# Reordered prologue of the cross-attention: first key/value projection split into two halves, V initialisation moved to GpSimd, second layer norm and loads rescheduled

A Trainium2 kernel in raw Bass, reviewed for correctness before it was run.

## The reference

~~~python
import numpy as np
import jax
import jax.numpy as jnp
def _softmax(x, axis=-1):
    return jax.nn.softmax(x, axis=axis)
def _gelu(x):
    return jax.nn.gelu(x, approximate=True)
def _silu(x):
    return jax.nn.silu(x)
def _sigmoid(x):
    return jax.nn.sigmoid(x)
def _layernorm(x, axis=-1, eps=1e-05):
    m = jnp.mean(x, axis=axis, keepdims=True)
    v = jnp.var(x, axis=axis, keepdims=True)
    return (x - m) / jnp.sqrt(v + eps)
def _scatter_add(tgt, idx, src, axis=0):
    return tgt.at[idx].add(src)
def _segment_sum(src, seg, n):
    return jax.ops.segment_sum(src, seg, n)
kernel_name = 'mk_perceiver_d1_seqx_r4_761e1c'
def setup_inputs(seed: int=0):
    np.random.seed(seed)
    _w = jnp.asarray
    def _rec_inputs():
        import jax
        import jax.numpy as jnp
        _rk = jax.random.key(seed)
        x = -0.0002928 + 1 * jax.random.normal(jax.random.fold_in(_rk, 1), (2, 256, 256), jnp.float32)
        _lenS = 256 - jax.random.randint(jax.random.fold_in(_rk, 7), (2,), 0, max(1, 256 // 4) + 1, jnp.int32)
        _lenS2 = 4096 - jax.random.randint(jax.random.fold_in(_rk, 8), (2,), 0, max(1, 4096 // 4) + 1, jnp.int32)
        _ctx_1024P = jax.random.normal(jax.random.fold_in(_rk, 11), (2, 16, 256), jnp.float32)
        _ctx_1024c = jax.random.dirichlet(jax.random.fold_in(_rk, 511), 0.3 * jnp.ones((16,), jnp.float32), (2, 4096))
        _ctx_1024t = jnp.einsum('bsk,bkd->bsd', _ctx_1024c, _ctx_1024P)
        _ctx_1024t = _ctx_1024t * jax.lax.rsqrt(jnp.mean(jnp.square(_ctx_1024t)) + 1e-12) * 0.953939
        ctx_1024 = -1.39393e-06 + 0.999914 * (_ctx_1024t + 0.3 * jax.random.normal(jax.random.fold_in(_rk, 611), (2, 4096, 256), jnp.float32))
        return (x, ctx_1024)
    x, ctx_1024 = _rec_inputs()
    def _L0_xattn_setup():
        import jax, jax.numpy as jnp
        import numpy as np
        D_MODEL = 256
        N_HEAD = 16
        D_HEAD = D_MODEL // N_HEAD
        key = jax.random.key(seed)
        ks = jax.random.split(key, 6)
        B, L, M = (2, 512, 512)
        q = jax.random.normal(ks[0], (B, L, D_MODEL), dtype=jnp.float32)
        kv = jax.random.normal(ks[1], (B, L, D_MODEL), dtype=jnp.float32)
        mem = jax.random.normal(ks[2], (B, M, D_MODEL), dtype=jnp.float32)
        s = 1.0 / np.sqrt(D_MODEL)
        w_q = jax.random.normal(ks[3], (D_MODEL, D_MODEL), dtype=jnp.float32) * s
        w_kv = jax.random.normal(ks[4], (D_MODEL, 2 * D_HEAD), dtype=jnp.float32) * s
        w_concat = jax.random.normal(ks[5], (D_MODEL, D_MODEL), dtype=jnp.float32) * s
        return {'q': q, 'kv': kv, 'mem': mem, 'w_q': w_q, 'w_kv': w_kv, 'w_concat': w_concat}
    _L0_xattn_all = _L0_xattn_setup()
    _L0_xattn_in = {k: v for k, v in _L0_xattn_all.items() if k in ('w_q', 'w_kv', 'w_concat')}
    del _L0_xattn_all
    def _L0_attn_setup():
        import jax, jax.numpy as jnp
        import numpy as np
        N, L, D_IN, H, HD, D_OUT = (4, 512, 256, 16, 64, 256)
        DIM = H * HD
        key = jax.random.key(seed)
        ks = jax.random.split(key, 5)
        s_in = 1.0 / np.sqrt(D_IN)
        s_d = 1.0 / np.sqrt(DIM)
        return {'data': jax.random.normal(ks[0], (N, L, D_IN), jnp.float32), 'W_qkv': jax.random.uniform(ks[1], (D_IN, 3 * DIM), jnp.float32, -s_in, s_in), 'b_qkv': jax.random.uniform(ks[2], (3 * DIM,), jnp.float32, -s_in, s_in), 'W_out': jax.random.uniform(ks[3], (DIM, D_OUT), jnp.float32, -s_d, s_d), 'b_out': jax.random.uniform(ks[4], (D_OUT,), jnp.float32, -s_d, s_d)}
    _L0_attn_all = _L0_attn_setup()
    _L0_attn_in = {k: v for k, v in _L0_attn_all.items() if k in ('W_qkv', 'b_qkv', 'W_out', 'b_out')}
    del _L0_attn_all
    def _L0_ffn_setup():
        import jax, jax.numpy as jnp
        import numpy as np
        E = 16
        K = 4
        NG = 4
        TG = 2
        SCALE = 2.5
        NORM_TOPK = True
        H = 256
        I = 128
        SH_I = I * 2
        B, S = (2, 512)
        key = jax.random.key(seed)
        ks = jax.random.split(key, 9)
        def w(k, shape, fan_in):
            return jax.random.normal(k, shape, jnp.float32) * (1.0 / np.sqrt(fan_in))
        return {'hidden_states': jax.random.normal(ks[0], (B, S, H), jnp.float32), 'gate_w': w(ks[1], (E, H), H), 'gate_bias': jnp.zeros((E,), jnp.float32), 'Wg': w(ks[2], (E, I, H), H), 'Wu': w(ks[3], (E, I, H), H), 'Wd': w(ks[4], (E, H, I), I), 'Ws_g': w(ks[5], (SH_I, H), H), 'Ws_u': w(ks[6], (SH_I, H), H), 'Ws_d': w(ks[7], (H, SH_I), SH_I)}
    _L0_ffn_all = _L0_ffn_setup()
    _L0_ffn_in = {k: v for k, v in _L0_ffn_all.items() if k in ('gate_w', 'gate_bias', 'Wg', 'Wu', 'Wd', 'Ws_g', 'Ws_u', 'Ws_d')}
    del _L0_ffn_all
    return {'x': x, 'ctx_1024': ctx_1024, 'L0_xattn_w_q': _L0_xattn_in['w_q'], 'L0_xattn_w_kv': _L0_xattn_in['w_kv'], 'L0_xattn_w_concat': _L0_xattn_in['w_concat'], 'L0_attn_W_qkv': _L0_attn_in['W_qkv'], 'L0_attn_b_qkv': _L0_attn_in['b_qkv'], 'L0_attn_W_out': _L0_attn_in['W_out'], 'L0_attn_b_out': _L0_attn_in['b_out'], 'L0_ffn_gate_w': _L0_ffn_in['gate_w'], 'L0_ffn_gate_bias': _L0_ffn_in['gate_bias'], 'L0_ffn_Wg': _L0_ffn_in['Wg'], 'L0_ffn_Wu': _L0_ffn_in['Wu'], 'L0_ffn_Wd': _L0_ffn_in['Wd'], 'L0_ffn_Ws_g': _L0_ffn_in['Ws_g'], 'L0_ffn_Ws_u': _L0_ffn_in['Ws_u'], 'L0_ffn_Ws_d': _L0_ffn_in['Ws_d']}
def reference(x, ctx_1024, L0_xattn_w_q, L0_xattn_w_kv, L0_xattn_w_concat, L0_attn_W_qkv, L0_attn_b_qkv, L0_attn_W_out, L0_attn_b_out, L0_ffn_gate_w, L0_ffn_gate_bias, L0_ffn_Wg, L0_ffn_Wu, L0_ffn_Wd, L0_ffn_Ws_g, L0_ffn_Ws_u, L0_ffn_Ws_d):
    import jax
    import jax.numpy as jnp
    def _L0_xattn_ref(q, kv, mem, w_q, w_kv, w_concat):
        import jax, jax.numpy as jnp
        import numpy as np
        D_MODEL = 256
        N_HEAD = 16
        D_HEAD = D_MODEL // N_HEAD
        B, L, D = q.shape
        c = jnp.concatenate([mem, kv], axis=1)
        qh = (q @ w_q).reshape(B, L, N_HEAD, D_HEAD).transpose(0, 2, 1, 3)
        kvp = c @ w_kv
        k, v = (kvp[..., :D_HEAD], kvp[..., D_HEAD:])
        attn_score = jnp.einsum('bhid,bjd->bhij', qh, k) / np.sqrt(D_HEAD)
        attn_prob = jax.nn.softmax(attn_score, axis=-1)
        out = jnp.einsum('bhij,bjd->bhid', attn_prob, v)
        out = out.transpose(0, 2, 1, 3).reshape(B, L, D)
        return out @ w_concat
    def _L0_attn_ref(data, W_qkv, b_qkv, W_out, b_out):
        import jax, jax.numpy as jnp
        import numpy as np
        N, L, D_IN, H, HD, D_OUT = (4, 512, 256, 16, 64, 256)
        DIM = H * HD
        n, l = (data.shape[0], data.shape[1])
        qkv = data @ W_qkv + b_qkv
        q = qkv[:, :, :DIM].reshape(n, l, H, HD)
        k = qkv[:, :, DIM:2 * DIM].reshape(n, l, H, HD)
        v = qkv[:, :, 2 * DIM:].reshape(n, l, H, HD)
        scores = jnp.einsum('nqhd,nkhd->nhqk', q, k)
        attention = jax.nn.softmax(scores / jnp.sqrt(jnp.float32(HD)), axis=3)
        out = jnp.einsum('nhql,nlhd->nqhd', attention, v).reshape(n, l, DIM)
        return out @ W_out + b_out
    def _L0_ffn_ref(hidden_states, gate_w, gate_bias, Wg, Wu, Wd, Ws_g, Ws_u, Ws_d):
        import jax, jax.numpy as jnp
        import numpy as np
        E = 16
        K = 4
        NG = 4
        TG = 2
        SCALE = 2.5
        NORM_TOPK = True
        H = 256
        I = 128
        SH_I = I * 2
        B, S = (2, 512)
        x = hidden_states
        b, s, h = x.shape
        n = b * s
        xf = x.reshape(n, h)
        logits = xf @ gate_w.T
        scores = jax.nn.sigmoid(logits)
        sfc = scores + gate_bias
        epg = E // NG
        grp = sfc.reshape(n, NG, epg)
        g_scores = jax.lax.top_k(grp, 2)[0].sum(-1)
        _, gidx = jax.lax.top_k(g_scores, TG)
        gmask = jax.nn.one_hot(gidx, NG, dtype=sfc.dtype).sum(1)
        emask = jnp.repeat(gmask, epg, axis=1)
        masked = jnp.where(emask > 0, sfc, -jnp.inf)
        _, topk_idx = jax.lax.top_k(masked, K)
        topk_w = jnp.take_along_axis(scores, topk_idx, axis=1)
        if K > 1 and NORM_TOPK:
            topk_w = topk_w / (topk_w.sum(-1, keepdims=True) + 1e-20)
        topk_w = topk_w * SCALE
        cw = (jax.nn.one_hot(topk_idx, E, dtype=topk_w.dtype) * topk_w[..., None]).sum(1)
        hg = jnp.einsum('nh,eih->nei', xf, Wg)
        hu = jnp.einsum('nh,eih->nei', xf, Wu)
        act = jax.nn.silu(hg) * hu
        y = jnp.einsum('nei,ne,ehi->nh', act, cw, Wd)
        shared = jax.nn.silu(xf @ Ws_g.T) * (xf @ Ws_u.T) @ Ws_d.T
        y = y + shared
        return (x + y.reshape(b, s, h)).astype(hidden_states.dtype)
    x = x + _L0_xattn_ref(_layernorm(x, axis=-1), ctx_1024, ctx_1024, L0_xattn_w_q, L0_xattn_w_kv, L0_xattn_w_concat)
    x = x + _L0_attn_ref(_layernorm(x, axis=-1), L0_attn_W_qkv, L0_attn_b_qkv, L0_attn_W_out, L0_attn_b_out)
    x = x + _L0_ffn_ref(_layernorm(x, axis=-1), L0_ffn_gate_w, L0_ffn_gate_bias, L0_ffn_Wg, L0_ffn_Wu, L0_ffn_Wd, L0_ffn_Ws_g, L0_ffn_Ws_u, L0_ffn_Ws_d)
    return x
_drawn_inputs = setup_inputs
def setup_inputs(seed=0):
    import zlib
    import numpy as np
    out = dict(_drawn_inputs(seed))
    spreads = {'L0_ffn_gate_bias': (0.0, 0.1)}
    factors = {}
    for name, (base, spread) in spreads.items():
        noise = np.random.default_rng([zlib.crc32(name.encode()), seed]).standard_normal(out[name].shape)
        drawn = base * np.exp(spread * noise) if base else spread * noise
        out[name] = jnp.asarray(drawn.astype(out[name].dtype))
    for name, factor in factors.items():
        out[name] = (out[name] * factor).astype(out[name].dtype)
    return out
~~~

## The kernel before

This version passed the check below.

Parts that the change does not touch are left out, as marked.

~~~python
from contextlib import ExitStack
import numpy as np
import concourse.bass as bass
from concourse import mybir
ALU = mybir.AluOpType
ACT = mybir.ActivationFunctionType
AX = mybir.AxisListType.X
F32 = mybir.dt.float32
BF16 = mybir.dt.bfloat16
I32 = mybir.dt.int32
F32R = mybir.dt.float32r
P = 128
B, L, D = 2, 256, 256
S = 4096
T = B * L // P
KD = D // P
XH, XD = 16, 16
KT = S // P
CW = 512
NCH = XH * L // CW
NBLK = CW // P
QUADS = KT // 4
VW = 32
AH, AD = 16, 64
DIM = AH * AD
NPAIR = AH // 2
AQ = KD * 2 * P
VG = 512
NCYC = NPAIR * B
E, I = 16, 128
NE = 2 + E
EU = KD * 2 * P
NG, TG, TOPK = 4, 2, 4
EPS = 1e-5
RSQRT_MAGIC = float(0x5F3759DF)
BIG = 3.0e38
FOR_EXP, FOR_MAX = slice(0, 64), slice(64, 128)
LEAD = NBLK + 1
SUMS_AT = 12
NPAIR_K = S // 1024
PRO = [("xT", 0), ("kv", 0, 0), ("qT", 0, 0), ("ks", 0, 0), ("ks", 0, 1), ("qs", 0), ("max", 0, 0, 0), ("max", 0, 1, 0),
       ("ks", 0, 2), ("ks", 0, 3), ("max", 0, 2, 0), ("max", 0, 3, 0), ("max", 0, 0, 1), ("kv", 0, 1), ("max", 0, 1, 1),
       ("max", 0, 2, 1), ("ks", 0, 4), ("ks", 0, 5), ("max", 0, 3, 1), ("max", 0, 0, 2), ("ks", 0, 6), ("ks", 0, 7),
       ("max", 0, 1, 2), ("qs", 1), ("max", 0, 2, 2), ("v", 0, 0), ("max", 0, 3, 2), ("qT", 1, 0), ("max", 0, 0, 3),
       ("v", 0, 1), ("max", 0, 1, 3), ("qs", 2), ("max", 0, 2, 3), ("xT", 1), ("max", 0, 3, 3), ("qT", 0, 1),
       ("max", 1, 0, 0), ("qs", 3), ("max", 1, 0, 1), ("qs", 4), ("max", 1, 0, 2), ("qT", 1, 1), ("max", 1, 0, 3),
       ("qs", 5), ("rows", 0)]
LATER = [("kv", 1, 0), ("qs", 6), ("v", 1, 0), ("ks", 1, 0), ("ks", 1, 1), ("ks", 1, 2), ("ks", 1, 3), ("kv", 1, 1),
         ("qs", 7), ("ks", 1, 4), ("ks", 1, 5), ("ks", 1, 6), ("ks", 1, 7), ("v", 1, 1)]
NCHUNK = B * NCH
def placed():
    at = {}
    for n, what in enumerate(LATER):
        at.setdefault((n // 3, 8 + 7 * (n % 3)), []).append(what)
    for c in range(8, NCHUNK):
        at.setdefault((c - 2, 14), []).append(("qs", c))
    for g in range(1, NCHUNK):
        at.setdefault((g - 1, 30), []).append(("rows", g))
    return at
BETWEEN = placed()
AT_ONCE, APART = {3: (0, 1)}, {1: (0,), 3: (1,)}
SIDES_AT = [AT_ONCE, AT_ONCE, AT_ONCE, APART, APART, AT_ONCE, APART, APART]
AHEAD_OF = [(c, blk, kp) for c in range(1, NCHUNK) for blk in range(NBLK) for kp in range(NPAIR_K)][NPAIR_K:]
def pair_at(g, s):
    n = (g * KT + s) // 2
    return AHEAD_OF[n] if n < len(AHEAD_OF) else None
def turns():
    exp_turn, max_turn = {}, {}
# ... lines 69 to 71 left out
    for g in range(NCHUNK):
        for s in range(KT):
            if s == SUMS_AT and g:
                max_turn["sums", g - 1] = len(max_turn)
            for what in BETWEEN.get((g, s), ()):
                exp_turn[what] = len(exp_turn)
            exp_turn["s", g, s] = len(exp_turn)
            if s % 2 == 0 and pair_at(g, s):
                max_turn[("max", *pair_at(g, s))] = len(max_turn)
    return exp_turn, max_turn
EXP_TURN, MAX_TURN = turns()
def fills():
    at = {1: [("q", 1), ("v", 0, 2), ("k", 1), ("v", 0, 3)]}
    for n in range(2, NCYC - 2):
        at[n] = [("k" if n % 2 else "q", n // 2 + 1)]
    at[2].append(("v", 1, 2))
    at[4].append(("v", 1, 3))
    return at
FILLS = fills()
PJ_ORDER = [what for n in sorted(FILLS) for what in FILLS[n]]
PJ_TURN = {what: n for n, what in enumerate(PJ_ORDER)}
V_ORDER = [("v", 0, 0), ("v", 0, 1), ("v", 1, 0), ("v", 1, 1)] + [what for what in PJ_ORDER if what[0] == "v"]
AT_TURN = {n: what for what, n in EXP_TURN.items()}
HALVED = [what for what in EXP_TURN if what[0] in ("qT", "kv")]
class Chain:
    def __init__(self, eng, sem):
        self.eng, self.sem, self.n, self.extra = eng, sem, 0, 0
    def loop(self, turn, per):
        self.start, self.per, self.extra = self.n, per, turn * per
    def end(self, turns):
        assert self.n - self.start == self.per, (self.n - self.start, self.per)
        self.n += self.per * (turns - 1)
        self.extra = 0
    def step(self, ins):
        self.n += 1
        ins.then_inc(self.sem, 1)
        self.eng.wait_ge(self.sem, self.extra + self.n)
def build(nc, x, ctxT, w_q, w_kv, w_cat, w_qk, w_v, b_qkv, w_out, b_out, gate_wT, gate_b, w_up, w_down, out):
    with ExitStack() as stack:
        def sb(name, shape, dt=F32):
            return stack.enter_context(nc.sbuf_tensor(name, shape, dt))
        def sem(name):
            return stack.enter_context(nc.semaphore(name))
        bank = [stack.enter_context(nc.psum_tensor(f"bank{i}", [P, 512], F32)) for i in range(4)]
        pairS = [stack.enter_context(nc.psum_tensor(f"pairS{i}", [P, 1024], F32)) for i in range(2)]
        ACC = bank[2]
        MISC = bank[3]
        EXP = [bank[0], bank[1], MISC]
        XB = [bank[0], bank[1]]
        OFF = pairS[(MAX_TURN["sums", NCHUNK - 2] + 1) % 2]
# ... lines 122 to 133 left out
        O = sb("O", [P, T, D])
# ... lines 135 to 148 left out
        PT = Pb[:].rearrange("p a (c k) -> p (a c) k", k=512)
# ... lines 150 to 154 left out
        with ExitStack() as cross:
            def xb(name, shape, dt=F32):
                return cross.enter_context(nc.sbuf_tensor(name, shape, dt))
# ... lines 158 to 169 left out
            V = [xb(f"V{b}", [P, KT, VW]) for b in range(B)]
# ... lines 171 to 176 left out
        wV = [sb(f"wV{i}", [P, KD * VG]) for i in range(2)]
        wVh, wVl = ([sb(f"{name}{i}", [P, KD * VG], F32R) for i in range(2)] for name in ("wVh", "wVl"))
        xh, xl = sb("xh", [P, KD, B * L], F32R), sb("xl", [P, KD, B * L], F32R)
        wAh, wAl = ([sb(f"{name}{i}", [P, AQ], F32R) for i in range(2)] for name in ("wAh", "wAl"))
        qb = [sb(f"qb{i}", [P, B * L]) for i in range(2)]
        vn = [sb(f"vn{i}", [P, T, VG]) for i in range(2)]
        wDh, wDl, hh, hl = ([sb(f"{name}{i}", [P, n], F32R) for i in range(2)] for name, n in (
            ("wDh", D), ("wDl", D), ("hh", 512), ("hl", 512)))
        wUh, wUl = [w[:] for w in wAh], [w[:] for w in wAl]
        x_in, wq_in, wkv_in = sem("x_in"), sem("wq_in"), sem("wkv_in")
        late_in = sem("late_in")
        ctx_in = [[sem(f"ctx_in{b}{s}") for s in range(2)] for b in range(B)]
        x1_in = sem("x1_in")
        exp_filled, exp_free = sem("exp_filled"), sem("exp_free")
        max_filled, max_free = sem("max_filled"), sem("max_free")
        low_done, pick_done = sem("low_done"), sem("pick_done")
        mneg_ready, dve_const = sem("mneg_ready"), sem("dve_const")
        wA_in, wV_in, wO_in, wU_in, wD_in = ([sem(f"{n}_in{i}") for i in range(2)] for n in ("wA", "wV", "wO", "wU", "wD"))
        out_done = sem("out_done")
        v_init, bq_done = sem("v_init"), sem("bq_done")
        ident_done, const_done = sem("ident_done"), sem("const_done")
        dve_chain, pool_chain = sem("dve_chain"), sem("pool_chain")
        ln_done, xnT_ps, xnT_done = sem("ln_done"), sem("xnT_ps"), sem("xnT_done")
        mparts_ready = sem("mparts_ready")
        pv_done = sem("pv_done")
# ... lines 202 to 211 left out
        wA_hi, wA_lo, wV_hi, wV_lo = sem("wA_hi"), sem("wA_lo"), sem("wV_hi"), sem("wV_lo")
        wU_hi, wU_lo, wD_hi, wD_lo, hT_hi, hT_lo = (sem(n) for n in ("wU_hi", "wU_lo", "wD_hi", "wD_lo",
                                                                     "hT_hi", "hT_lo"))
        up_ps, sil_done, hT_done, down_ps, down_read = (sem("up_ps"), sem("sil_done"), sem("hT_done"),
                                                        sem("down_ps"), sem("down_read"))
        x_dram = x.rearrange("b (t p) d -> p (b t) d", p=P)
        out_dram = out.rearrange("b (t p) d -> p (b t) d", p=P)
        block = stack.enter_context(nc.Block())
        @block.sync
        def _(sp):
            sp.dma_start(xs[:, 0:2, :], x_dram[:, 0:2, :]).then_inc(x_in, 16)
            sp.dma_start(wkv[:], w_kv.rearrange("(k p) n -> p k n", p=P)).then_inc(wkv_in, 16)
            sp.dma_start(wq[:], w_q.rearrange("(k p) n -> p k n", p=P)).then_inc(wq_in, 16)
            def load_ctx(b, s):
                sp.dma_start(ctx[s][:], ctxT[b].rearrange("(k p) s -> p k s", p=P)[
                    :, :, s * S // 2:(s + 1) * S // 2]).then_inc(ctx_in[b][s], 16)
            load_ctx(0, 0)
            sp.dma_start(xs[:, 2:4, :], x_dram[:, 2:4, :]).then_inc(x1_in, 16)
            load_ctx(0, 1)
            for s in range(2):
                sp.wait_ge(exp_filled, EXP_TURN["kv", 0, s] + 1)
                load_ctx(1, s)
            sp.dma_start(wcat[:], w_cat.rearrange("(k p) n -> p k n", p=P)).then_inc(late_in, 16)
            sp.dma_start(gwT[:], gate_wT.rearrange("(k p) n -> p k n", p=P)).then_inc(late_in, 16)
            def load(buf, src, n, landed):
                row = src[n] if isinstance(n, int) else src[bass.ds(n, 1)].rearrange("o p n -> (o p) n")
                sp.dma_start(buf[:], row).then_inc(landed, 16)
            for i in range(2):
                load(wA[i], w_qk, i, wA_in[i])
                load(wO[i], w_out, i, wO_in[i])
            for i in range(2):
                load(wU[i], w_up, i, wU_in[i])
                load(wD[i], w_down, i, wD_in[i])
            sp.dma_start(bqkv[:], b_qkv).then_inc(late_in, 16)
            for j in range(2):
                sp.dma_start(bo2[:, j, :], b_out.rearrange("(o n) -> o n", o=1)).then_inc(late_in, 16)
            sp.dma_start(gb[:], gate_b.rearrange("(o n) -> o n", o=1).broadcast_to([P, E])
                         ).then_inc(late_in, 16)
            sp.wait_ge(exp_filled, EXP_TURN["kv", 1, 1] + 1)
            for g in range(2):
                load(wV[g], w_v, g, wV_in[g])
            for n in range(2, NPAIR):
                sp.wait_ge(wA_lo, n - 1)
                load(wA[n % 2], w_qk, n, wA_in[n % 2])
                if n >= 3:
                    sp.wait_ge(wO_used, 2 * n - 4)
                    load(wO[(n - 1) % 2], w_out, n - 1, wO_in[(n - 1) % 2])
            sp.wait_ge(wO_used, 2 * NPAIR - 2)
            load(wO[1], w_out, NPAIR - 1, wO_in[1])
            for n in (2, 3):
                sp.wait_ge(up_ps, n - 1)
                load(wU[n % 2], w_up, n, wU_in[n % 2])
            for n in (2, 3):
                sp.wait_ge(down_ps, n - 1)
                load(wD[n % 2], w_down, n, wD_in[n % 2])
                sp.wait_ge(wU_lo, n - 1)
                load(wU[n % 2], w_up, n + 2, wU_in[n % 2])
            with sp.Fori(0, NE // 2 - 3) as i:
                for par in range(2):
                    sp.wait_ge(wD_lo, i * 2 + (par + 1))
                    load(wD[par], w_down, i * 2 + (par + 4), wD_in[par])
                    sp.wait_ge(wU_lo, i * 2 + (par + 3))
                    load(wU[par], w_up, i * 2 + (par + 6), wU_in[par])
            for n in (NE - 2, NE - 1):
                sp.wait_ge(wD_lo, n - 3)
                load(wD[n % 2], w_down, n, wD_in[n % 2])
            for b in range(B):
                sp.wait_ge(down_read, 2 * NE - 1 + b)
                tiles = slice(2 * b, 2 * b + 2)
                sp.dma_start(out_dram[:, tiles, :], xs[:, tiles, :]).then_inc(out_done, 16)
            sp.wait_ge(out_done, 32)
        @block.gpsimd
        def _(pool):
            ch = Chain(pool, pool_chain)
            TT, CP = nc.gpsimd.tensor_tensor, nc.gpsimd.tensor_copy
            ch.step(nc.gpsimd.memset(ident[:], 0.0))
            nc.gpsimd.affine_select(out=ident[:], in_=ident[:], compare_op=ALU.not_equal, fill=1.0, base=0,
                                    pattern=[[-1, P]], channel_multiplier=1).then_inc(ident_done, 1)
            pool.wait_ge(ident_done, 1)
            for m in (*pickK, *pickQ):
                ins = nc.gpsimd.memset(m[:].bitcast(F32), 0.0)
            ch.step(ins)
            for m, n, at in ((pickK[0], 4, (0, 48, 64, 112)), (pickK[1], 4, (16, 80)),
                             (pickQ[0], 8, (0, 16, 64, 80)), (pickQ[1], 8, (48, 112))):
                src = ident[:].rearrange("p (j c) -> p j c", j=n)[:, :, 0:XD]
                for c in at:
                    CP(m[:, :, c:c + XD], src)
            CP(identr[:], ident[:]).then_inc(pick_done, 1)
            for m in mparts:
                ins = nc.gpsimd.memset(m[:].bitcast(F32), 0.0)
            ch.step(ins)
            ch.step(nc.gpsimd.memset(one_row[:], 1.0))
            nc.gpsimd.memset(cw[:, :, 0:2], 1.0).then_inc(const_done, 1)
            for c in range(NCHUNK):
                hi, lo = mparts[c % 2][:, :, 32:98:64], mparts[c % 2][:, :, 33:98:64]
                least = mneg[:, c % 2, :].unsqueeze(2).broadcast_to([P, NBLK, 2])
                pool.wait_ge(mneg_ready, c + 1)
                if c >= 2:
                    pool.wait_ge(exp_filled, EXP_TURN["rows", c - 2] + 1)
                ch.step(CP(hi, least))
                TT(lo, least, hi.bitcast(F32), ALU.subtract).then_inc(mparts_ready, 1)
            def low_proj(p):
                pool.wait_ge(wA_hi, p + 1)
                TT(wAl[p % 2][:], wA[p % 2][:], wAh[p % 2][:].bitcast(F32), ALU.subtract).then_inc(wA_lo, 1)
            def low_values(g):
                pool.wait_ge(wV_hi, g + 1)
                TT(wVl[g][:], wV[g][:], wVh[g][:].bitcast(F32), ALU.subtract).then_inc(wV_lo, 1)
            def normalize(u):
                pool.wait_ge(s_rcp, u + 1)
                w = sp_[:, u % 4, :].rearrange("p (h k) -> p h k", h=2)
                TT(w, w, srd[:, u % 4, :].unsqueeze(2).broadcast_to([P, 2, L]), ALU.mult).then_inc(s_norm, 1)
# ... lines 323 to 333 left out
            def low_x():
                pool.wait_ge(x_hi, 1)
                TT(xl[:], xnT[:], xh[:].bitcast(F32), ALU.subtract).then_inc(x_lo, 1)
            def low(dst, full, high, e, high_done, used, done):
                pool.wait_ge(high_done, e - 1)
                if not (isinstance(e, int) and e < 4):
                    pool.wait_ge(used, e - 1)
                TT(dst, full, high.bitcast(F32), ALU.subtract).then_inc(done, 1)
                pool.wait_ge(done, e - 1)
            def low_up(e, par):
                low(wUl[par], wU[par][:], wUh[par], e, wU_hi, up_ps, wU_lo)
# ... lines 345 to 367 left out
        def _(pe):
# ... lines 369 to 378 left out
            known = [0, 0]
            def have(what):
                if EXP_TURN[what] + 1 > known[0]:
                    known[0] = EXP_TURN[what] + 1
                    pe.wait_ge(exp_free, known[0])
                if what in HALVED and HALVED.index(what) + 1 > known[1]:
                    known[1] = HALVED.index(what) + 1
                    pe.wait_ge(low_done, known[1])
            def exp_bank(what):
                n = EXP_TURN[what]
                if n >= 3:
                    have(AT_TURN[n - 3])
                return EXP[n % 3]
            def max_bank(what):
                n = MAX_TURN[what]
                if n >= 2:
                    pe.wait_ge(max_free, n - 1)
                return pairS[n % 2]
            def x_T(b):
                dst = exp_bank(("xT", b))
                pe.wait_ge(ln_done, b + 1)
                batch_T(xn, b, dst).then_inc(exp_filled, 1)
            def q_T(m, b):
                dst = exp_bank(("qT", m, b))
                if m == 0:
                    have(("xT", b))
                    if b == 0:
                        pe.wait_ge(wq_in, 16)
                for k in range(KD):
                    last = mm(dst[:, 0:L], wq[:, k, m * P:(m + 1) * P], xnT[:, k, b * L:(b + 1) * L],
                              start=(k == 0), stop=(k == KD - 1))
                last.then_inc(exp_filled, 1)
            def kv_proj(b, s):
                dst = exp_bank(("kv", b, s))
                pe.wait_ge(ctx_in[b][s], 16)
                if b + s == 0:
                    pe.wait_ge(wkv_in, 16)
                for k in range(KD):
                    for j in range(4):
                        last = mm(dst[32 * j:32 * j + 32, :], wkv[:, k, :],
                                  ctx[s][:, k, j * 512:(j + 1) * 512],
                                  start=(k == 0), stop=(k == KD - 1))
                last.then_inc(exp_filled, 1)
            def k_rows(b, t):
                dst, n, j = exp_bank(("ks", b, t)), 2 * b + t // 4, t % 4
                have(("kv", b, t // 4))
                if b + t == 0:
                    pe.wait_ge(pick_done, 1)
                mm(dst[:], pickK[0][:, j, :], kvh[:, n % 2, :], start=True, stop=False)
                mm(dst[:], pickK[1][:, j, :], kvl[:, n % 2, :], start=False, stop=True).then_inc(exp_filled, 1)
            def v_rows_of(b, s):
                dst, n = exp_bank(("v", b, s)), 2 * b + s
                have(("kv", b, s))
                for t in range(4):
                    cols = slice(t * P, (t + 1) * P)
                    mm(dst[:, cols], kvh[:, n % 2, cols], identr[:], start=True, stop=False)
                    last = mm(dst[:, cols], kvl[:, n % 2, cols], identr[:], start=False, stop=True)
                last.then_inc(exp_filled, 1)
            def q_rows(c):
                dst, b = exp_bank(("qs", c)), c // NCH
                for i in range(2):
                    h = 2 * (c % NCH) + i
                    have(("qT", h // 8, b))
                    src = slice(b * L, (b + 1) * L)
                    mm(dst[:, i * L:(i + 1) * L], pickQ[0][:, h % 8, :], qh[:, h // 8, src], start=True, stop=False)
                    last = mm(dst[:, i * L:(i + 1) * L], pickQ[1][:, h % 8, :], ql[:, h // 8, src],
                              start=False, stop=True)
                last.then_inc(exp_filled, 1)
            def max_rows(c):
                dst = exp_bank(("rows", c))
                pe.wait_ge(mparts_ready, c + 1)
                for i in range(NBLK):
                    last = mm(dst[0:98, i * P:(i + 1) * P], mparts[c % 2][:, i, :], identr[:], start=True, stop=True)
                last.then_inc(exp_filled, 1)
            turn_of = {"xT": x_T, "qT": q_T, "kv": kv_proj, "ks": k_rows, "v": v_rows_of, "qs": q_rows,
                       "rows": max_rows}
            def max_ready(c, blk, kp):
# ... lines 456 to 458 left out
                return max_bank(("max", c, blk, kp))
            def max_half(c, blk, kp, i, dst, rows):
                at, k = c * CW + blk * P, (2 * kp + i) * 512
                last = mm(dst[:, i * 512:(i + 1) * 512], qparts[rows, at:at + P],
                          kparts[c // NCH][rows, k:k + 512], start=True, stop=True)
                if i:
                    last.then_inc(max_filled, 1)
            def scores(g, s, dst, rows):
                mm(dst[:], kparts[g // NCH][rows, s * P:(s + 1) * P], qparts[rows, g * CW:(g + 1) * CW],
                   start=True, stop=True).then_inc(exp_filled, 1)
            def weighted(g, v, side):
                have(("s", g, 4 * v + 3))
# ... lines 471 to 485 left out
            def close_T(b):
                if b == 0:
                    pe.wait_ge(max_free, MAX_TURN["sums", NCHUNK - 2])
                else:
                    pe.wait_ge(o_done, 1)
                batch_T(O, b, OFF[:, 0:512] if b == 0 else bank[1]).then_inc(oT_ps, 1)
            def close_product(b):
                if b == 0:
# ... lines 494 to 543 left out
            G = NCHUNK
            PJ, SB, PTB, AOB, OUTB = [half[0], half[1]], [half[2], half[3]], XB[0], XB[1], [ACC, MISC]
# ... lines 546 to 565 left out
            def bank_moved(what):
                if what[0] == "v":
                    pe.wait_ge(v_moved, V_ORDER.index(what) + 1)
                else:
                    pe.wait_ge(q_moved if what[0] == "q" else k_moved, what[1] + 2)
            def fill(what):
                n = PJ_TURN[what]
# ... lines 573 to 629 left out
            first, second = slice(0, L), slice(L, 2 * L)
            pe.wait_ge(max_free, len(MAX_TURN))
            pe.wait_ge(xl_done, 1)
            rows_of(0, 0, PJ[0][:, first], first, q_ps)
# ... lines 634 to 676 left out
            GB, UB, DB = [half[0], half[1]], [half[2], half[3]], [XB, [ACC, MISC]]
# ... lines 678 to 746 left out
        def _(act):
            A = nc.scalar.activation
            def batch_move(b, src):
                return A(xnT[:, :, b * L:(b + 1) * L], src.rearrange("p (k n) -> p k n", k=KD), ACT.Copy)
            def norm_batch_move(n, b, src):
                act.wait_ge(xnT_ps, n - 2)
                batch_move(b, src).then_inc(xnT_done, 1)
            def close_move(b):
                act.wait_ge(oT_ps, b + 1)
                batch_move(b, bank[1][:]).then_inc(oT_done, 1)
            def filled(what):
                n = EXP_TURN[what]
                act.wait_ge(exp_filled, n + 1)
                return EXP[n % 3][:]
            def x_move(b):
                batch_move(b, filled(("xT", b))).then_inc(exp_free, 1)
            def q_high(m, b):
                src = filled(("qT", m, b))
                A(qh[:, m, b * L:(b + 1) * L], src[:, 0:L], ACT.Copy).then_inc(exp_free, 1)
            def kv_high(b, s):
                src = filled(("kv", b, s))
                A(kvh[:, (2 * b + s) % 2, :], src, ACT.Copy).then_inc(exp_free, 1)
            def k_move_rows(b, t):
                src = filled(("ks", b, t))
                if b + t == 0:
                    act.wait_ge(dve_const, 1)
                A(kparts[b][:, t * 512:(t + 1) * 512], src, ACT.Identity, bias=ones_at[:, 0:1]).then_inc(exp_free, 1)
            def v_move_rows(b, s):
                src = filled(("v", b, s))
                if b + s == 0:
                    act.wait_ge(v_init, 2 * B)
                nat = src.rearrange("p (t j c) -> p j t c", t=4, j=4)
                A(V[b][:, s * 16:(s + 1) * 16, 0:XD].rearrange("p (j t) c -> p j t c", t=4),
                  nat[:, :, :, XD:2 * XD], ACT.Copy).then_inc(exp_free, 1)
            def q_move_rows(c):
                src = filled(("qs", c))
                A(qparts[:, c * CW:(c + 1) * CW], src, ACT.Copy).then_inc(exp_free, 1)
            def max_move(c):
                src = filled(("rows", c))
                if c == NCHUNK - 1:
                    A(qparts[96:98, c * CW:(c + 1) * CW], src[96:98, :], ACT.Copy)
                A(qparts[32:34, c * CW:(c + 1) * CW], src[32:34, :], ACT.Copy).then_inc(exp_free, 1)
            move_of = {"xT": x_move, "qT": q_high, "kv": kv_high, "ks": k_move_rows, "v": v_move_rows,
                       "qs": q_move_rows, "rows": max_move}
            def sums_move(g):
                act.wait_ge(pv_done, g * QUADS + QUADS)
                if g:
                    act.wait_ge(max_filled, MAX_TURN["sums", g - 1] + 1)
                A(accS[:], ACC[:], ACT.Copy).then_inc(acc_saved, 1)
            for what in PRO:
                if what[0] != "max":
                    move_of[what[0]](*what[1:])
            for g in range(NCHUNK):
                for s in range(KT):
# ... lines 801 to 805 left out
                    if s % 4 == 0 and quad >= 2:
                        act.wait_ge(pv_done, quad - 1)
                    A(PT[:, s % 8, :], src, ACT.Exp, scale=1.0 / np.sqrt(XD)).then_inc(exp_free, 1)
            PJ, SB = [half[0], half[1]], [half[2], half[3]]
            def q_move(p, cols, n, src):
# ... lines 811 to 815 left out
            def v_move(what, src):
                act.wait_ge(v_ps, V_ORDER.index(what) + 1)
                A(vn[what[1]][:, what[2], :], src, ACT.Copy).then_inc(v_moved, 1)
            def fill_move(what):
                src = PJ[PJ_TURN[what] % 2]
# ... lines 821 to 839 left out
            def high_proj(p):
                act.wait_ge(wA_in[p % 2], 16 * (p // 2 + 1))
                act.wait_ge(k_ps, p if p >= 3 else 2)
                act.wait_ge(wA_lo, p - 1)
                A(wAh[p % 2][:], wA[p % 2][:], ACT.Copy).then_inc(wA_hi, 1)
            first, second = slice(0, L), slice(L, 2 * L)
            act.wait_ge(bq_done, 1)
# ... lines 847 to 855 left out
            act.wait_ge(xnT_ps, 2)
            A(xh[:, :, second], bank[1][:].rearrange("p (k n) -> p k n", k=KD), ACT.Copy).then_inc(xh_done, 1)
            q_move(0, second, 2, PJ[0])
            high_proj(2)
# ... lines 860 to 873 left out
            def high_x():
                act.wait_ge(xnT_done, 2)
                A(xh[:], xnT[:], ACT.Copy).then_inc(x_hi, 1)
            norm_batch_move(5, 0, XB[0][:])
            norm_batch_move(6, 1, XB[1][:])
            GB = [half[0], half[1]]
            def silu(e, par):
# ... lines 881 to 883 left out
                A(hsil[par], GB[par], ACT.Silu).then_inc(sil_done, 1)
            def high(dst, full, e, here, at, used, low, done):
                act.wait_ge(here, at)
                if not (isinstance(e, int) and e < 4):
                    act.wait_ge(used, e - 1)
                    act.wait_ge(low, e - 3)
                A(dst, full, ACT.Copy).then_inc(done, 1)
            def high_up(e, par, turn):
                high(wUh[par], wU[par][:], e, wU_in[par], turn * 16 + 16, up_ps, wU_lo, wU_hi)
# ... lines 893 to 922 left out
        def _(dve):
            ch = Chain(dve, dve_chain)
            TT, TS, CP = nc.vector.tensor_tensor, nc.vector.tensor_scalar, nc.vector.tensor_copy
            STT = nc.vector.scalar_tensor_tensor
            def layer_norm(tiles=range(T)):
                c = slice(tiles[0], tiles[-1] + 1)
                for t in tiles:
# ... lines 930 to 950 left out
            def oT_move():
                dve.wait_ge(oT_ps, 1)
                CP(xnT[:, :, 0:L], OFF[:, 0:512].rearrange("p (k n) -> p k n", k=KD)).then_inc(oT_done, 1)
            def high(dst, full, here, done):
                dve.wait_ge(here, 16)
                CP(dst[:], full[:]).then_inc(done, 1)
            def x_low(b, src):
                cols = slice(b * L, (b + 1) * L)
                dve.wait_ge(xh_done, b + 1)
                TT(xl[:, :, cols], src.rearrange("p (k n) -> p k n", k=KD), xh[:, :, cols].bitcast(F32), ALU.subtract
                   ).then_inc(xl_done, 1)
            def x_parts(src):
                dve.wait_ge(xnT_ps, 1)
                CP(xh[:, :, 0:L], src.rearrange("p (k n) -> p k n", k=KD)).then_inc(xh_done, 1)
                x_low(0, src)
            def low_part(what):
                n = EXP_TURN[what]
                if what[0] == "qT":
                    m, cols = what[1], slice(what[2] * L, (what[2] + 1) * L)
                    dst, high, src = ql[:, m, cols], qh[:, m, cols], EXP[n % 3][:, 0:L]
                else:
                    i = (2 * what[1] + what[2]) % 2
                    dst, high, src = kvl[:, i, :], kvh[:, i, :], EXP[n % 3][:]
                dve.wait_ge(exp_free, n + 1)
                TT(dst, src, high.bitcast(F32), ALU.subtract).then_inc(low_done, 1)
            def row_max(c, blk, kp):
                n = MAX_TURN["max", c, blk, kp]
                dve.wait_ge(max_filled, n + 1)
                nc.vector.reduce_max(mxp[:, c % 2 * NBLK + blk, kp:kp + 1], pairS[n % 2][:], AX).then_inc(max_free, 1)
                if (blk, kp) == (NBLK - 1, NPAIR_K - 1):
                    block_max(c, n)
            def block_max(c, n):
                dve.wait_ge(max_free, n + 1)
                if c >= 2:
                    dve.wait_ge(mparts_ready, c - 1)
                nc.vector.tensor_reduce(out=mneg[:, c % 2, :], in_=mxp[:, c % 2 * NBLK:(c % 2 + 1) * NBLK, :],
                                        op=ALU.max, axis=AX, negate=True).then_inc(mneg_ready, 1)
            def sums_rows(g, src, done):
                b, c = g // NCH, g % NCH
                quarters = src.rearrange("p (i k c) -> p i c k", i=NBLK, k=4)
                ch.step(nc.vector.reduce_sum(osum[:], quarters[:, :, 0:XD + 1, :], AX))
                ch.step(nc.vector.reciprocal(oden[:], osum[:, :, XD]))
                den = oden[:].rearrange("p (h t o) -> p h t o", t=2, o=1)
                dst = O[:, 2 * b:2 * b + 2, c * 2 * XD:(c + 1) * 2 * XD].rearrange("p t (h d) -> p h t d", h=2)
                TT(dst, osum[:, :, 0:XD].rearrange("p (h t) d -> p h t d", t=2), den.broadcast_to([P, 2, 2, XD]),
                   ALU.mult).then_inc(done, 1)
            dve.wait_ge(x_in, 16)
            layer_norm(range(0, 2))
            for b in range(B):
                nc.vector.memset(V[b][:], 0.0).then_inc(v_init, 1)
                dve.wait_ge(v_init, 2 * b + 1)
                nc.vector.memset(V[b][:, :, XD:XD + 1], 1.0).then_inc(v_init, 1)
            dve.wait_ge(ident_done, 1)
            both = ident[:].rearrange("p (a c) -> p a c", a=2)[:, :, 32:34]
            nc.vector.tensor_reduce(out=ones_at[:], in_=both, op=ALU.add, axis=mybir.AxisListType.XY
                                    ).then_inc(dve_const, 1)
            dve.wait_ge(x1_in, 16)
            layer_norm(range(2, 4))
            for what in PRO:
                if what[0] == "max":
                    row_max(*what[1:])
                elif what in HALVED:
                    low_part(what)
            for g in range(NCHUNK):
                for s in range(KT):
                    if s == 2 and g == NCHUNK - 1:
                        oT_move()
                        for i in range(2):
                            high(wAh[i], wA[i], wA_in[i], wA_hi)
                        close(0)
                        for i in range(2):
                            high(wVh[i], wV[i], wV_in[i], wV_hi)
                    if s == 20 and g == NCHUNK - 1:
                        x_parts(OFF[:, 0:512])
                        TS(bq8[:], bqkv[:, 0, :], 1.0 / np.sqrt(AD), None, ALU.mult).then_inc(bq_done, 1)
                    if s == SUMS_AT and g:
                        n = MAX_TURN["sums", g - 1]
# ... lines 1028 to 1034 left out
            PJ, SB = [half[0], half[1]], [half[2], half[3]]
            def k_move(p, cols, n, src):
                dve.wait_ge(k_ps, n)
                if p >= 2:
                    dve.wait_ge(s_ps, 4 * p - 4)
                TS(kTb[p % 2][:, cols], src[:, cols], bqkv[:, 1, p:p + 1], None, ALU.add).then_inc(k_moved, 1)
            def row_max(u):
                dve.wait_ge(s_ps, u + 1)
                nc.vector.tensor_reduce(out=smx[:, u % 4, :], in_=SB[u % 2].rearrange("p (h k) -> p h k", h=2),
                                        op=ALU.max, axis=AX, negate=True).then_inc(s_max, 1)
            def reciprocals(u):
                dve.wait_ge(s_exp, u + 1)
                nc.vector.reciprocal(srd[:, u % 4, :], sden[:, u % 4, :]).then_inc(s_rcp, 1)
            def pT_move(u):
                dve.wait_ge(pT_ps, u + 1)
# ... lines 1050 to 1089 left out
            UB, DB = [half[2], half[3]], [XB, [ACC, MISC]]
# ... lines 1091 to 1181 left out
def kernel(x, ctx_1024, L0_xattn_w_q, L0_xattn_w_kv, L0_xattn_w_concat, L0_attn_W_qkv, L0_attn_b_qkv, L0_attn_W_out,
# ... lines 1183 to 1209 left out
    args = [nc.dram_tensor(k, v.shape, mybir.dt.from_np(v.dtype), kind="ExternalInput").ap()
            for k, v in arrays.items()]
    args.append(nc.dram_tensor("out", (B, L, D), F32, kind="ExternalOutput").ap())
# ... lines 1213 to 1216 left out
~~~

## The change

The prologue should reach its first exponentials sooner. The first context half is loaded and projected in two pieces of 1024 keys, so key rows can be built once the first piece has landed, using only the 64 partitions that piece fills. The zero-and-one initialisation of V moves from VectorE to GpSimd, and the layer norm of batch 1 runs later in VectorE's order. `PRO` and the order of the loads are rearranged to match.

~~~diff
--- before.py
+++ after.py
@@ -37,15 +37,15 @@
 FOR_EXP, FOR_MAX = slice(0, 64), slice(64, 128)
 LEAD = NBLK + 1
 SUMS_AT = 12
 NPAIR_K = S // 1024
-PRO = [("xT", 0), ("kv", 0, 0), ("qT", 0, 0), ("ks", 0, 0), ("ks", 0, 1), ("qs", 0), ("max", 0, 0, 0), ("max", 0, 1, 0),
-       ("ks", 0, 2), ("ks", 0, 3), ("max", 0, 2, 0), ("max", 0, 3, 0), ("max", 0, 0, 1), ("kv", 0, 1), ("max", 0, 1, 1),
-       ("max", 0, 2, 1), ("ks", 0, 4), ("ks", 0, 5), ("max", 0, 3, 1), ("max", 0, 0, 2), ("ks", 0, 6), ("ks", 0, 7),
-       ("max", 0, 1, 2), ("qs", 1), ("max", 0, 2, 2), ("v", 0, 0), ("max", 0, 3, 2), ("qT", 1, 0), ("max", 0, 0, 3),
-       ("v", 0, 1), ("max", 0, 1, 3), ("qs", 2), ("max", 0, 2, 3), ("xT", 1), ("max", 0, 3, 3), ("qT", 0, 1),
-       ("max", 1, 0, 0), ("qs", 3), ("max", 1, 0, 1), ("qs", 4), ("max", 1, 0, 2), ("qT", 1, 1), ("max", 1, 0, 3),
-       ("qs", 5), ("rows", 0)]
+PRO = [("kv", 0, 0, 0), ("xT", 0), ("ks", 0, 0), ("ks", 0, 1), ("qT", 0, 0), ("qs", 0), ("max", 0, 0, 0),
+       ("max", 0, 1, 0), ("kv", 0, 0, 1), ("max", 0, 2, 0), ("max", 0, 3, 0), ("ks", 0, 2), ("ks", 0, 3), ("max", 0, 0, 1),
+       ("qT", 1, 0), ("max", 0, 1, 1), ("kv", 0, 1), ("max", 0, 2, 1), ("max", 0, 3, 1), ("ks", 0, 4), ("ks", 0, 5),
+       ("max", 0, 0, 2), ("xT", 1), ("max", 0, 1, 2), ("ks", 0, 6), ("ks", 0, 7), ("max", 0, 2, 2), ("qs", 1),
+       ("max", 0, 3, 2), ("qT", 0, 1), ("max", 0, 0, 3), ("v", 0, 0), ("max", 0, 1, 3), ("qs", 2), ("max", 0, 2, 3),
+       ("v", 0, 1), ("max", 0, 3, 3), ("qs", 3), ("max", 1, 0, 0), ("qT", 1, 1), ("max", 1, 0, 1), ("qs", 4),
+       ("max", 1, 0, 2), ("qs", 5), ("max", 1, 0, 3), ("rows", 0)]
 LATER = [("kv", 1, 0), ("qs", 6), ("v", 1, 0), ("ks", 1, 0), ("ks", 1, 1), ("ks", 1, 2), ("ks", 1, 3), ("kv", 1, 1),
          ("qs", 7), ("ks", 1, 4), ("ks", 1, 5), ("ks", 1, 6), ("ks", 1, 7), ("v", 1, 1)]
 NCHUNK = B * NCH
 def placed():
@@ -92,8 +92,12 @@
 PJ_TURN = {what: n for n, what in enumerate(PJ_ORDER)}
 V_ORDER = [("v", 0, 0), ("v", 0, 1), ("v", 1, 0), ("v", 1, 1)] + [what for what in PJ_ORDER if what[0] == "v"]
 AT_TURN = {n: what for what, n in EXP_TURN.items()}
 HALVED = [what for what in EXP_TURN if what[0] in ("qT", "kv")]
+def kv_turn(b, t):
+    return ("kv", 0, 0, t // 2) if (b, t // 4) == (0, 0) else ("kv", b, t // 4)
+def kv_rows(what):
+    return slice(64 * what[3], 64 * what[3] + 64) if len(what) == 4 else slice(0, P)
 class Chain:
     def __init__(self, eng, sem):
         self.eng, self.sem, self.n, self.extra = eng, sem, 0, 0
     def loop(self, turn, per):
@@ -185,8 +189,9 @@
         wUh, wUl = [w[:] for w in wAh], [w[:] for w in wAl]
         x_in, wq_in, wkv_in = sem("x_in"), sem("wq_in"), sem("wkv_in")
         late_in = sem("late_in")
         ctx_in = [[sem(f"ctx_in{b}{s}") for s in range(2)] for b in range(B)]
+        first_in = [sem(f"first_in{i}") for i in range(2)]
         x1_in = sem("x1_in")
         exp_filled, exp_free = sem("exp_filled"), sem("exp_free")
         max_filled, max_free = sem("max_filled"), sem("max_free")
         low_done, pick_done = sem("low_done"), sem("pick_done")
@@ -220,17 +225,22 @@
         @block.sync
         def _(sp):
             sp.dma_start(xs[:, 0:2, :], x_dram[:, 0:2, :]).then_inc(x_in, 16)
             sp.dma_start(wkv[:], w_kv.rearrange("(k p) n -> p k n", p=P)).then_inc(wkv_in, 16)
-            sp.dma_start(wq[:], w_q.rearrange("(k p) n -> p k n", p=P)).then_inc(wq_in, 16)
+            def load_first(i):
+                keys = slice(i * S // 4, (i + 1) * S // 4)
+                sp.dma_start(ctx[0][:, :, keys], ctxT[0].rearrange("(k p) s -> p k s", p=P)[:, :, keys]
+                             ).then_inc(first_in[i], 16)
             def load_ctx(b, s):
                 sp.dma_start(ctx[s][:], ctxT[b].rearrange("(k p) s -> p k s", p=P)[
                     :, :, s * S // 2:(s + 1) * S // 2]).then_inc(ctx_in[b][s], 16)
-            load_ctx(0, 0)
+            load_first(0)
+            sp.dma_start(wq[:], w_q.rearrange("(k p) n -> p k n", p=P)).then_inc(wq_in, 16)
             sp.dma_start(xs[:, 2:4, :], x_dram[:, 2:4, :]).then_inc(x1_in, 16)
+            load_first(1)
             load_ctx(0, 1)
             for s in range(2):
-                sp.wait_ge(exp_filled, EXP_TURN["kv", 0, s] + 1)
+                sp.wait_ge(exp_filled, EXP_TURN[kv_turn(0, 4 * s + 3)] + 1)
                 load_ctx(1, s)
             sp.dma_start(wcat[:], w_cat.rearrange("(k p) n -> p k n", p=P)).then_inc(late_in, 16)
             sp.dma_start(gwT[:], gate_wT.rearrange("(k p) n -> p k n", p=P)).then_inc(late_in, 16)
             def load(buf, src, n, landed):
@@ -301,8 +311,12 @@
                 ins = nc.gpsimd.memset(m[:].bitcast(F32), 0.0)
             ch.step(ins)
             ch.step(nc.gpsimd.memset(one_row[:], 1.0))
             nc.gpsimd.memset(cw[:, :, 0:2], 1.0).then_inc(const_done, 1)
+            for b in range(B):
+                nc.gpsimd.memset(V[b][:], 0.0).then_inc(v_init, 1)
+                pool.wait_ge(v_init, 2 * b + 1)
+                nc.gpsimd.memset(V[b][:, :, XD:XD + 1], 1.0).then_inc(v_init, 1)
             for c in range(NCHUNK):
                 hi, lo = mparts[c % 2][:, :, 32:98:64], mparts[c % 2][:, :, 33:98:64]
                 least = mneg[:, c % 2, :].unsqueeze(2).broadcast_to([P, NBLK, 2])
                 pool.wait_ge(mneg_ready, c + 1)
@@ -407,29 +421,33 @@
                 for k in range(KD):
                     last = mm(dst[:, 0:L], wq[:, k, m * P:(m + 1) * P], xnT[:, k, b * L:(b + 1) * L],
                               start=(k == 0), stop=(k == KD - 1))
                 last.then_inc(exp_filled, 1)
-            def kv_proj(b, s):
-                dst = exp_bank(("kv", b, s))
-                pe.wait_ge(ctx_in[b][s], 16)
-                if b + s == 0:
+            def kv_proj(b, s, part=None):
+                if part is None:
+                    dst, groups = exp_bank(("kv", b, s)), range(4)
+                    pe.wait_ge(ctx_in[b][s], 16)
+                else:
+                    dst, groups = exp_bank(("kv", b, s, part)), (2 * part, 2 * part + 1)
+                    pe.wait_ge(first_in[part], 16)
                     pe.wait_ge(wkv_in, 16)
                 for k in range(KD):
-                    for j in range(4):
+                    for j in groups:
                         last = mm(dst[32 * j:32 * j + 32, :], wkv[:, k, :],
                                   ctx[s][:, k, j * 512:(j + 1) * 512],
                                   start=(k == 0), stop=(k == KD - 1))
                 last.then_inc(exp_filled, 1)
             def k_rows(b, t):
                 dst, n, j = exp_bank(("ks", b, t)), 2 * b + t // 4, t % 4
-                have(("kv", b, t // 4))
+                have(kv_turn(b, t))
                 if b + t == 0:
                     pe.wait_ge(pick_done, 1)
-                mm(dst[:], pickK[0][:, j, :], kvh[:, n % 2, :], start=True, stop=False)
-                mm(dst[:], pickK[1][:, j, :], kvl[:, n % 2, :], start=False, stop=True).then_inc(exp_filled, 1)
+                rows = kv_rows(kv_turn(b, t))
+                mm(dst[:], pickK[0][rows, j, :], kvh[rows, n % 2, :], start=True, stop=False)
+                mm(dst[:], pickK[1][rows, j, :], kvl[rows, n % 2, :], start=False, stop=True).then_inc(exp_filled, 1)
             def v_rows_of(b, s):
                 dst, n = exp_bank(("v", b, s)), 2 * b + s
-                have(("kv", b, s))
+                have(kv_turn(b, 4 * s + 3))
                 for t in range(4):
                     cols = slice(t * P, (t + 1) * P)
                     mm(dst[:, cols], kvh[:, n % 2, cols], identr[:], start=True, stop=False)
                     last = mm(dst[:, cols], kvl[:, n % 2, cols], identr[:], start=False, stop=True)
@@ -762,11 +780,12 @@
                 batch_move(b, filled(("xT", b))).then_inc(exp_free, 1)
             def q_high(m, b):
                 src = filled(("qT", m, b))
                 A(qh[:, m, b * L:(b + 1) * L], src[:, 0:L], ACT.Copy).then_inc(exp_free, 1)
-            def kv_high(b, s):
-                src = filled(("kv", b, s))
-                A(kvh[:, (2 * b + s) % 2, :], src, ACT.Copy).then_inc(exp_free, 1)
+            def kv_high(*at):
+                what = ("kv", *at)
+                src, rows = filled(what), kv_rows(what)
+                A(kvh[rows, (2 * at[0] + at[1]) % 2, :], src[rows, :], ACT.Copy).then_inc(exp_free, 1)
             def k_move_rows(b, t):
                 src = filled(("ks", b, t))
                 if b + t == 0:
                     act.wait_ge(dve_const, 1)
@@ -968,10 +987,10 @@
                 if what[0] == "qT":
                     m, cols = what[1], slice(what[2] * L, (what[2] + 1) * L)
                     dst, high, src = ql[:, m, cols], qh[:, m, cols], EXP[n % 3][:, 0:L]
                 else:
-                    i = (2 * what[1] + what[2]) % 2
-                    dst, high, src = kvl[:, i, :], kvh[:, i, :], EXP[n % 3][:]
+                    i, rows = (2 * what[1] + what[2]) % 2, kv_rows(what)
+                    dst, high, src = kvl[rows, i, :], kvh[rows, i, :], EXP[n % 3][rows, :]
                 dve.wait_ge(exp_free, n + 1)
                 TT(dst, src, high.bitcast(F32), ALU.subtract).then_inc(low_done, 1)
             def row_max(c, blk, kp):
                 n = MAX_TURN["max", c, blk, kp]
@@ -995,19 +1014,16 @@
                 TT(dst, osum[:, :, 0:XD].rearrange("p (h t) d -> p h t d", t=2), den.broadcast_to([P, 2, 2, XD]),
                    ALU.mult).then_inc(done, 1)
             dve.wait_ge(x_in, 16)
             layer_norm(range(0, 2))
-            for b in range(B):
-                nc.vector.memset(V[b][:], 0.0).then_inc(v_init, 1)
-                dve.wait_ge(v_init, 2 * b + 1)
-                nc.vector.memset(V[b][:, :, XD:XD + 1], 1.0).then_inc(v_init, 1)
             dve.wait_ge(ident_done, 1)
             both = ident[:].rearrange("p (a c) -> p a c", a=2)[:, :, 32:34]
             nc.vector.tensor_reduce(out=ones_at[:], in_=both, op=ALU.add, axis=mybir.AxisListType.XY
                                     ).then_inc(dve_const, 1)
-            dve.wait_ge(x1_in, 16)
-            layer_norm(range(2, 4))
             for what in PRO:
+                if what == ("qT", 0, 0):
+                    dve.wait_ge(x1_in, 16)
+                    layer_norm(range(2, 4))
                 if what[0] == "max":
                     row_max(*what[1:])
                 elif what in HALVED:
                     low_part(what)
~~~

## The check

The check is the build for the chip, then a run in the instruction-level simulator with its race detector on. The run must end, and the outputs must be finite and agree with the reference within bounds. The ways it can end:

A. it passes
B. a data race: two accesses to the same memory (SBUF, PSUM or DRAM) that nothing orders, a PSUM bank conflict among them
C. a semaphore race: a wait that different increments can meet, or an increment or clear that is not ordered with a wait and can change what the wait sees
D. deadlock or hang: instructions wait on each other for ever, whether the build finds the cycle, the simulator stops, or the run times out
E. NaN or inf turns up in an output or on the way
F. wrong values: finite, but they differ from the reference by more than the check allows
G. a read of memory that was never written or still holds another tile's data, or an access out of bounds
H. the build refuses the kernel: no space, an operand or instruction that the hardware rules do not allow, or a check of the builder such as low-precision accumulation
I. the chip stops the program with an error

## The review, before the run

**Turn tables.** `PRO` now holds 26 exp turns (kv000=0, xT0=1, ks0=2, ks1=3, qT00=4, qs0=5, kv001=6, …, rows0=25) where it held 25. It still holds 20 max turns in the same relative order, so `MAX_TURN`, `AHEAD_OF` and `OFF` do not move. Every later exp turn shifts by one bank. Bank choice and release both come from `EXP_TURN`, through `exp_bank` and `have(AT_TURN[n - 3])`. The final score turn moves from bank[0] to bank[1], which `close_T(1)` overwrites. Before the last weighted product PE runs `have(("s", g, 4 * v + 3))`, so it has waited for every `exp_free`. `close_T(1)` also waits for `o_done`. Safe.

**Deadlock.** PE, ScalarE and VectorE follow the same `PRO` order.
- ks00 needs `exp_free` 1 and `low_done` 1, both from turn 0. Turn 0 needs only DMAs and GpSimd's `ident_done`.
- xT0 needs the first layer norm, which precedes VectorE's loop.
- xT1 (turn 13) needs the second layer norm, which VectorE runs before qT00. That norm waits only for `x1_in`, and SP has no wait ahead of that load.
- Each max pair's key rows and `qs` come earlier: ks2/ks3 before kp=1, ks4/ks5 before kp=2, ks6/ks7 before kp=3, qs1 before chunk 1.
- qs4 and qs5 need qT10, which is turn 9.

No wait points forward.

**Split projection.** Part 0 uses groups 0 and 1: keys 0..1023, output partitions 0..63. Part 1 uses groups 2 and 3: keys 1024..2047, partitions 64..127. `load_first(i)` writes exactly those columns, and each part waits for its own `first_in[part]`. `kv_high` and `low_part` touch only `kv_rows(what)`, so the unwritten half of the PSUM bank is never read.

**Key rows.** `pickK[:, j, :]` is nonzero only on rows 32j..32j+15. For t=0,1 these lie in 0..63, and for t=2,3 in 64..127, which matches `kv_turn`. Without the slice, ks00 would read the unwritten half of `kvh`; `kvh[rows, n % 2, :]` prevents that. A 64-row matmul starting at partition 64 is already used through `FOR_MAX`. The dropped terms were zeros, so the values do not change.

**`low_done` counts.** `HALVED` is kv000, qT00, kv001, qT10, kv01, qT01, qT11, then the later two. VectorE increments in that order. `v_rows_of(0, 0)` waits for kv001, index 2, which needs `low_done` 3 and so covers both halves.

**Buffer reuse.**
- `ctx[0]` is reloaded after `exp_filled` 7, when both parts have been consumed.
- `kvh` slot 0 is rewritten at kv(1,0), a turn past 25. ScalarE has by then waited for all ks and v products of slot 0.
- ScalarE writes rows 64..127 of slot 0 at turn 6. PE's turn 3 already waited for VectorE's turn-0 subtraction.

**V on GpSimd.** `v_init` still receives four increments, now all from Pool. The waits at 1 and 3 need every increment issued so far. `act.wait_ge(v_init, 2 * B)` precedes the first write of V, and PE reads V only after ScalarE's `exp_free`. No buffer allocated after the `cross` scope reuses V's space. Pool's memsets follow `pick_done`, so they block no early PE turn.

**Least trusted place.** VectorE's V memsets also made VectorE wait on its own later work between the two layer norms, and those waits are gone. `low_part(kv000)` waits only for ScalarE, so the tail of layer norm 0 may be unacknowledged when layer norm 1 starts. A scratch tile shared by both calls could then be reported as a race. `c = slice(tiles[0], tiles[-1] + 1)` points to scratch kept per tile. The outputs are separate tiles of `xn`, and `ch.step` orders the steps inside a call. The body is not shown, so this is not fully closed.

**Build rules.** 64-partition operands start at 0 or 64, VectorE's operands share a quadrant, and only two semaphores are added. `ctx_in[0][0]` is merely unused.

Chances: A 0.89, B 0.04, C 0.01, D 0.015, E 0.005, F 0.01, G 0.01, H 0.015, I 0.005.

Forecast: A

## The result

The version passed the check. It also gave the right result on a Trainium2 chip.

## Which parts matter

Each of these was run through the same check:

- the change without its part at lines 999 to 1010 (from `for b in range(B):`) of the kernel before: failed with a data race ("RaceCondition: Single-core race (core 0) / WRITE(V0) without proper synchronization with prior op WRITE(V0) which is DVE instruction #18, but this WRITE is only synchronized with DVE instructions through #0. / Prior Instruction I-6366 : DVE Memset out=[dt.float32@V0_set:[[1024, 128], [1, 1024]]] mode=Const constant=0  update:S[v_init]++1")

## Why

**One owner for V.** After the change only GpSimd initialises V. Each batch does `memset(V[b][:], 0.0)`, then `pool.wait_ge(v_init, 2 * b + 1)`, then the column of ones. That is four increments from one engine. The waits at 1 and 3 therefore cannot be met before the zero fill just issued is done, and ScalarE's `act.wait_ge(v_init, 2 * B)` means all four memsets are done before the first copy into V.

The run with a part left out bears on this place. With VectorE's lines 999 to 1010 kept, GpSimd still carried its new memsets, so two engines filled V and `v_init` received eight increments. ScalarE's wait for 4, and each engine's own waits, could then be met by a mixture.

The check reported a write of V0 that was ordered only "with DVE instructions through #0", against VectorE's zero memset, instruction #18. The message does not name the second writer. GpSimd's memset fits, since nothing orders it after VectorE's. As the code stands, adding the GpSimd fill thus needs VectorE's fill deleted, or ordered against it.

**The half-filled projection.** At turn 0, `kv_proj` with part 0 writes partitions 0 to 63 of its bank. `kv_high` reads `src[rows, :]` and `low_part` reads `EXP[n % 3][rows, :]`, with `kv_rows` giving the same 64 rows. `k_rows` then multiplies `pickK[0][rows, j, :]` by `kvh[rows, n % 2, :]` and `pickK[1][rows, j, :]` by `kvl[rows, n % 2, :]`. For t=0 and 1 the nonzero rows of `pickK` start at 0 and 32; for t=2 and 3 they start at 64 and 96. The dropped rows carried zero weight. Leaving the slice off would have fed the unwritten half of `kvh` into the products of turns 2 and 3 (not run).

**Accumulation.** The two or four groups of `kv_proj` are open at once in one bank, since k is the outer loop. Each writes its own 32 partitions. The Trainium skill's PSUM page says that groups in different quadrants of one bank are independent. Splitting the groups by j, not by k, keeps that property.

**Waits for both halves.** `v_rows_of` reads all 128 rows of its `kvh` and `kvl` slot, and it calls `have(kv_turn(b, 4 * s + 3))`. For b=0 and s=0 this is the second part, turn 6 and index 2 of `HALVED`, so PE waits for `exp_free` 7 and `low_done` 3. ScalarE makes the `exp_free` increments in order and VectorE the `low_done` increments, so both halves are covered. The reload of `ctx[0]` waits on the same turn, `exp_filled` 7. Naming part 0 there would have let the DMA overwrite keys still to be projected (not run).

**Turn counts.** The prologue grew from 25 to 26 exp turns, so every later turn uses the next bank of three. Banks and releases both derive from `EXP_TURN`, so they shift together. The 20 max turns keep their order.

**The later layer norm.** VectorE reaches it just before ("qT", 0, 0), after `low_part` of turn 0, and the wait shown directly before it is on `x1_in`. SP issues that load before its first wait. PE's ("xT", 1) is turn 13 and needs `ln_done` 2, which does not depend on any later turn.

**Not settled.** The left-out run restored the memsets and the early second layer norm together, so it does not test the layer norm's new place separately. The body of `layer_norm` is omitted. The pass shows no race between its two calls, but not the line that prevents one.

## On a chip

The simulator pass with its race detector leaves open whether the chip's own timing exposes something that is not modelled, and the reported run on a Trainium2 chip gave the right result. The Trainium skill's VectorE page says that consecutive VectorE instructions without a semaphore can read stale data; the layer-norm lines that would show such waits are omitted, so the chip result rests on one reported outcome only. No timing is shown, so whether the first exponentials start sooner is open.

## The review in hindsight

The forecast was right. The deciding steps were the row-by-row match of `kv_rows`, `pickK` and `kv_turn`, and the `low_done` count of 3 for `v_rows_of(0, 0)`. The turn numbers, 26 exp turns against 25, also hold when counted again.

On V, the review wrote "`v_init` still receives four increments, now all from Pool". That is the property which the left-out run breaks: with VectorE's memsets kept, the check reports a race on V0.

The place called least trusted was the layer-norm scratch. The pass shows no fault there, and its body is omitted, so leaving it as "not fully closed" was fair.

One argument could have gone further. For `kvh` slot 0 at turn 6, the review cites "PE's turn 3 already waited for VectorE's turn-0 subtraction", which holds and covers VectorE's read. PE's reads at turns 2 and 3 are kept apart from ScalarE's write twice over: the rows are disjoint, 64 to 127 against 0 to 63, and ScalarE has waited for `exp_filled` 3 and 4 in its own moves of those turns.

## What to carry to other kernels

When initialisation moves from one engine to another, check that the old writer is gone, or ordered against the new one, and that no wait on the semaphore can be met by different increments. Here keeping both writers gave a data race on V0. When a producer is split into parts, list every reader and confirm that it either touches only the rows of its part or waits for every part; waiting for the last one covers both here because the counts rise in order. When accumulation groups are open at once in one PSUM bank and each starts with its own clear, check that they stay in different quadrants, which the PSUM page gives as independent.
